# A change to a kernel

A Trainium2 kernel in raw Bass. Each change is traced through the code before it is run; then its result is given, and at the end why.

## The inputs

From the reference program:

~~~python
kernel_name = 'mk_seq_preln_d2_jaxref_r8_4417a1'
~~~

The reference program's inputs, by name, type and shape:

~~~text
L0_attn_x: float32 [2, 1024, 128]
L0_attn_ln1_g: float32 [2, 128]
L0_attn_ln1_b: float32 [2, 128]
L0_attn_ln2_g: float32 [2, 128]
L0_attn_ln2_b: float32 [2, 128]
L0_attn_wq: float32 [2, 128, 128]
L0_attn_bq: float32 [2, 128]
L0_attn_wk: float32 [2, 128, 128]
L0_attn_bk: float32 [2, 128]
L0_attn_wv: float32 [2, 128, 128]
L0_attn_bv: float32 [2, 128]
L0_attn_wo: float32 [2, 128, 128]
L0_attn_w1: float32 [2, 128, 512]
L0_attn_b1: float32 [2, 512]
L0_attn_w2: float32 [2, 512, 128]
L0_ffn_wqkv: float32 [2, 128, 1536]
L0_ffn_q_scale: float32 [2, 64]
L0_ffn_k_scale: float32 [2, 64]
L0_ffn_wo: float32 [2, 512, 128]
L0_ffn_ln_g: float32 [2, 128]
L0_ffn_ln_b: float32 [2, 128]
L0_ffn_w1: float32 [2, 128, 682]
L0_ffn_b1: float32 [2, 682]
L0_ffn_w2: float32 [2, 341, 128]
L0_ffn_b2: float32 [2, 128]
L1_attn_qkv_w: float32 [128, 384]
L1_attn_qkv_b: float32 [384]
L1_attn_rq_w: float32 [128, 32]
L1_attn_rq_b: float32 [32]
L1_attn_rkv_w: float32 [128, 64]
L1_attn_rkv_b: float32 [64]
L1_attn_rout_w: float32 [32, 128]
L1_attn_rout_b: float32 [128]
L1_attn_out_w: float32 [128, 128]
L1_attn_out_b: float32 [128]
L1_attn_gl_w: float32 [8, 1]
L1_attn_gr_w: float32 [8, 1]
L1_ffn_Wr: float32 [128, 64]
L1_ffn_br: float32 [64]
L1_ffn_Wup: float32 [64, 128, 32]
L1_ffn_bup: float32 [64, 32]
L1_ffn_Wgate: float32 [64, 128, 32]
L1_ffn_bgate: float32 [64, 32]
L1_ffn_Wdown: float32 [64, 32, 128]
L1_ffn_bdown: float32 [64, 128]
~~~

## The kernel

This version passes the check below. Parts that the changes do not touch are left out, as marked.

~~~python
from collections import namedtuple
from contextlib import ExitStack
import numpy as np
import concourse.bass as bass
from concourse import mybir
P = 128
T = 2048
SEQ = 1024
NB = T // SEQ
NT = T // P
TPS = SEQ // P
CH = 512
NCH = T // CH
# ... lines 14 to 20 left out
E = 64
EH = 32
GROUP = 64
# ... lines 24 to 36 left out
def build(nc, a, out):
    ctx = ExitStack()
    with ctx, nc.allow_non_contiguous_dma(reason="biases as columns, one element per partition"):
        uses = {}
        def sb(name, shape, dt=F32, stack=ctx):
            uses[name] = uses.get(name, 0) + 1
            return stack.enter_context(nc.sbuf_tensor(name if uses[name] == 1 else f"{name}_{uses[name]}", shape, dt))
        groups = {}
        def sems(phase, names, stack=ctx):
# ... lines 46 to 55 left out
        def chain(eng, sem, base=0):
            count = [0]
            def step(ins):
                count[0] += 1
                ins.then_inc(sem, 1)
                eng.wait_ge(sem, base + count[0])
            return step
        psb = ctx.enter_context(nc.psum_tensor("psb", [P, 8, CH], F32))
        X = sb("X", [P, T])
        H = sb("H", [P, T])
        XL = sb("XL", [P, T])
        ident = sb("ident", [P, P])
# ... lines 68 to 74 left out
        bank = [psb[:, i, :] for i in range(8)]
        def cs(c):
            return slice(c * CH, (c + 1) * CH)
# ... lines 78 to 80 left out
        def layer_norm(tag, src, dst, gain=None, bias=None, loads=None, shift=False, add=None, shifted=None, then=None, squares=None, twice=None, armed=None):
# ... lines 82 to 84 left out
            with ExitStack() as st:
# ... lines 86 to 109 left out
                with nc.Block() as block:
# ... lines 111 to 217 left out
                    def _(dve):
# ... lines 219 to 229 left out
                        def scale(c):
# ... lines 231 to 273 left out
        def full_attention(tag, QH, QL, KH, KL, V, scale, result, bias, loads):
            KB = SEQ // P
            units = [(n, h) for n in range(NT) for h in range(2)]
            NU = len(units)
# ... lines 278 to 573 left out
        def local_maxima(tag, Q, KM, masks, ends, first, MT):
            NG = 2 * NT
            g = scored, maxed, split, turned, moved, cleared = sems("maxima", "scored maxed split turned moved cleared")
            with ExitStack() as st:
                mx = sb(f"{tag}_mx", [P, NT, 4, 4], stack=st)
                parts = sb(f"{tag}_parts", [P, 2, 4, 8, 4], BF16, stack=st)
                rest = sb(f"{tag}_rest", [P, 2, 4, 4], stack=st)
# ... lines 581 to 794 left out
        lg, lb, bo = (sb(f"F_c{n}", [P, 1], stack=fst) for n in range(3))
# ... lines 796 to 840 left out
        with ExitStack() as st:
# ... lines 842 to 864 left out
            armed, = sems("first", "armed")
            ARMED = 16 * (len(attention_weights(0)) + 1)
            loaded, turned, kept, made = sems("start", "loaded turned kept made")
# ... lines 868 to 900 left out
            for l in range(LAYERS):
                with ExitStack() as sa:
# ... lines 903 to 911 left out
                    with ExitStack() as sc:
# ... lines 913 to 942 left out
                        def combine(dve, scale):
                            def rest(n):
# ... lines 945 to 1001 left out
                with ExitStack() as sa:
# ... lines 1003 to 1027 left out
                    def activate(act, finish):
# ... lines 1029 to 1031 left out
                        for u in range(4 * NCH):
# ... lines 1033 to 1035 left out
                            act.activation(sg[:, u % 2, :], bank[u % 4], ACT.Sigmoid, bias=bhs[:, u % 4:u % 4 + 1],
                                           scale=1.702).then_inc(sig_rdy, 1)
# ... lines 1038 to 1063 left out
        with ExitStack() as st:
            layer_norm("n3", X, H, add=H, shifted=XL)
            for l in range(LAYERS):
                with ExitStack() as sa:
# ... lines 1068 to 1074 left out
                    with ExitStack() as sc:
# ... lines 1076 to 1173 left out
                        def activate(act, exp):
                            def stage(n, o):
                                act.activation(hst[:, o, :], hs[:, ds(n * P, P)], ACT.Copy).then_inc(staged, 1)
                            def tile(n, o, first, last):
# ... lines 1178 to 1181 left out
                                act.activation(V[:, ds(n, 1), :, :].rearrange("p o h d -> p (o h d)"), bank[4], ACT.Copy).then_inc(v_kept, 1)
                                if not last:
                                    stage(n + 2, o)
                                act.wait_ge(summed, n + 1)
                                act.activation(rn[:, o, :], rn[:, o, :], ACT.Sqrt).then_inc(rooted, 1)
                            def keep(n):
                                act.wait_ge(turned, n + 1)
                                act.activation(QT[:, :, ds(n * P, P)], bank[5].rearrange("p (j n) -> p j n", n=P), ACT.Copy).then_inc(q_kept, 1)
                                act.activation(KT[:, :, ds(P + n * P, P)], bank[6].rearrange("p (j n) -> p j n", n=P), ACT.Copy).then_inc(k_kept, 1)
# ... lines 1191 to 1212 left out
                g = loaded, drawn, a_rdy, g_rdy, gelu_rdy, hid_out, sum_rdy, added, tabled = sems(
# ... lines 1214 to 1250 left out
                with ExitStack() as sa:
                    gl = sb("F_gl", [P, 2, CH], stack=sa)
                    hb = sb("F_hb", [P, 2, CH], stack=sa)
                    NJ = len(FFN_BLOCKS)
                    NU = NCH * NJ
                    def fetch(sp):
                        if more:
                            issue(sp, drawn, table_parts(l + 1))
                            sp.wait_ge(loaded, issue(sp, loaded, window_weights(l + 1)))
                        else:
                            sp.wait_ge(loaded, issue(sp, loaded, g_weights()))
# ... lines 1262 to 1276 left out
                    def multiply(pe, ready, distribute):
# ... lines 1278 to 1282 left out
                        for u in range(NU):
# ... lines 1284 to 1289 left out
                            pe.matmul(psb[0:m, 2 * (u % 2), :], F_w1[:, FFN_HID + o:FFN_HID + o + m], XL[:, cs(c)], start=True, stop=True).then_inc(g_rdy, 1)
                            pe.matmul(psb[0:m, 2 * (u % 2) + 1, :], F_w1[:, o:o + m], XL[:, cs(c)], start=True, stop=True).then_inc(a_rdy, 1)
# ... lines 1292 to 1299 left out
                    def activate(act, finish):
                        finish(0)
                        act.activation(warm[:], eps[:, 0:1], ACT.Gelu)
                        for u in range(NU):
# ... lines 1304 to 1308 left out
                            act.activation(gl[0:m, u % 2, :], psb[0:m, 2 * (u % 2), :], ACT.Gelu, bias=bag[0:m, 3 + j:4 + j]).then_inc(gelu_rdy, 1)
# ... lines 1310 to 1342 left out
        LH = 4
        LD = LH * DH
        LT = H
        with ExitStack() as st:
            with ExitStack() as sa:
# ... lines 1348 to 1353 left out
                g = loaded, qk_rdy, q_out, k_out, v_rdy, v_out, masked = sems("G1", "loaded qk_rdy q_out k_out v_rdy v_out masked", st)
                def fetch(sp):
                    sp.dma_start(bits[:].bitcast(U16), a["c_bits"]).then_inc(loaded, 16)
                    sp.wait_ge(loaded, 16)
# ... lines 1358 to 1360 left out
                def multiply(pe, ready, distribute):
                    for c in range(NCH):
                        o = 3 * (c % 2)
                        pe.wait_ge(ready, c + 1)
                        for i, out_ in enumerate((q_out, k_out)):
                            if c >= 2:
                                pe.wait_ge(out_, c - 1)
                            pe.matmul(bank[o + i], wqkv[:, i * P:(i + 1) * P], XL[:, cs(c)], start=True, stop=True).then_inc(qk_rdy, 1)
# ... lines 1369 to 1392 left out
                def activate(act, finish):
                    for c in range(NCH):
                        o = 3 * (c % 2)
                        act.wait_ge(qk_rdy, 2 * c + 1)
                        act.activation(QN[:, cs(c)], bank[o], ACT.Identity, bias=bqkv[:, 0:1]).then_inc(q_out, 1)
                        act.wait_ge(qk_rdy, 2 * c + 2)
                        act.activation(KN[:, cs(c)], bank[o + 1], ACT.Identity, bias=bqkv[:, 1:2]).then_inc(k_out, 1)
                        act.wait_ge(v_rdy, c + 1)
                        for j in range(4):
                            own = VM[:, 4 * c + j, :].rearrange("p (h n) -> p h n", h=4)[:, :, 0:P].rearrange("p h (q n) -> p h q n", q=4)[:, :, :, 0:DH]
                            act.activation(own, psb[:, o + 2, j * P:(j + 1) * P].rearrange("p (q h d) -> p h q d", q=4, h=4), ACT.Copy).then_inc(v_out, 1)
# ... lines 1404 to 1420 left out
                g = (rq_rdy, proj, rq_out, keyed, valued, wturned, wkept, composed, settled, emptied, scored, maxed, split, turned, moved, remoted,
                     rescored, exped, mixed, blanked, inverted, latent, rem_rdy, gate_rdy, gate, diff, prod, out_rdy, added) = sems(
# ... lines 1423 to 1430 left out
                rest = sb("G_lrest", [P, 2, NCH, 2, LH], stack=sa)
# ... lines 1432 to 1449 left out
                def multiply(pe, pooled, summed, closed):
                    pe.wait_ge(pooled, 3)
                    pe.wait_ge(summed, 2 * NT - 2)
# ... lines 1453 to 1462 left out
                    pe.wait_ge(summed, 2 * NT)
                    pe.transpose(psb[:, 7, 0:P], wrout[:], ident[:]).then_inc(wturned, 1)
# ... lines 1465 to 1471 left out
                    for f in range(2):
# ... lines 1473 to 1486 left out
                        last.then_inc(scored, 1)
                    for f in range(2):
                        pe.wait_ge(split, 5 * (f + 1))
# ... lines 1490 to 1493 left out
                        last.then_inc(turned, 1)
# ... lines 1495 to 1510 left out
                    for f in range(2):
                        pe.wait_ge(exped, f + 1)
# ... lines 1513 to 1521 left out
                    def remote_gate(c):
                        pe.matmul(bank[c], W23[lane(c), 0:P], LO[lane(c), :], start=False, stop=True, tile_position=(LD * c, 0),
                                  skip_group_check=True).then_inc(gate_rdy, 1)
# ... lines 1525 to 1548 left out
                def activate(act):
                    act.wait_ge(rq_rdy, 1)
                    act.activation(rq[:], bank[4], ACT.Identity, bias=brq[:, 0:1]).then_inc(rq_out, 1)
                    act.wait_ge(wturned, 1)
                    act.activation(wT[:], psb[:, 7, 0:P], ACT.Copy).then_inc(wkept, 1)
                    act.wait_ge(composed, 1)
                    act.activation(W23[:], psb[:, 7, P:3 * P], ACT.Copy)
                    act.activation(bout2[:], psb[:, 7, 3 * P + 1:3 * P + 2], ACT.Identity, bias=bout[:, 0:1])
                    act.activation(cst[:, 0:1], psb[:, 7, 3 * P:3 * P + 1], ACT.Copy).then_inc(settled, 1)
                    act.wait_ge(turned, 1)
                    act.activation(mt[:, part(0)], bank[0][:, part(0)], ACT.Copy).then_inc(moved, 1)
                    for f in range(2):
                        act.wait_ge(rescored, f + 1)
                        act.activation(pr.rearrange("p o (c f x) -> p c f o x", c=NCH, f=2)[:, :, f, :, :],
                                       psb[:, 4 * f:4 * f + 4, :].rearrange("p c (o x) -> p c o x", o=2), ACT.Exp, scale=DH ** -0.5).then_inc(exped, 1)
                    act.activation(warm[:], eps[:, 0:1], ACT.Sigmoid)
                    act.wait_ge(settled, 1)
                    for i, c in enumerate(ORDER):
                        act.wait_ge(gate_rdy, i + 1)
                        act.activation(gt[:, cs(c)], bank[c], ACT.Sigmoid, bias=cst[:, 0:1]).then_inc(gate, 1)
                def side(pool):
                    pool.memset(parts[:], 0.0).then_inc(emptied, 1)
                    pool.wait_ge(emptied, 1)
                    for f in range(2):
                        step = chain(pool, split, 5 * f)
# ... lines 1574 to 1579 left out
                        step(pool.tensor_tensor(rest[:, 0, :, :, :], m, slot[0], ALU.subtract))
                        step(pool.tensor_copy(slot[1], rest[:, 0, :, :, :]))
                        step(pool.tensor_tensor(rest[:, 1, :, :, :], rest[:, 0, :, :, :], slot[1], ALU.subtract))
                        step(pool.tensor_copy(slot[2], rest[:, 1, :, :, :]))
                def combine(dve, close):
# ... lines 1585 to 1591 left out
                    for f in range(2):
                        dve.wait_ge(scored, f + 1)
# ... lines 1594 to 1599 left out
                    dve.wait_ge(turned, 2)
# ... lines 1601 to 1651 left out
        with ExitStack() as st:
            wr = sb("M_wr", [P, E], stack=st)
            br = sb("M_br", [P, E], stack=st)
# ... lines 1655 to 1657 left out
            bu, bg = (sb(f"M_{n}", [P, 3], stack=st) for n in ("bu", "bg"))
# ... lines 1659 to 1663 left out
            def up_weights(b, o):
                return [(wu[:, o, :].rearrange("p (e h) -> p e h", h=EH), a["L1_ffn_Wup"][ds(4 * b, 4)].rearrange("e d h -> d e h")),
                        (wg[:, o, :].rearrange("p (e h) -> p e h", h=EH), a["L1_ffn_Wgate"][ds(4 * b, 4)].rearrange("e d h -> d e h")),
                        (bu[:, o:o + 1], a["L1_ffn_bup"].rearrange("e (h o) -> (e h) o", o=1)[ds(b * P, P), :]),
                        (bg[:, o:o + 1], a["L1_ffn_bgate"].rearrange("e (h o) -> (e h) o", o=1)[ds(b * P, P), :])]
# ... lines 1669 to 1674 left out
                return 16 * len(parts)
            layer_norm("n6", X, XL, loads=lambda sp, sem: issue(
                sp, sem, [(wr[:], a["L1_ffn_Wr"]), (br[:], a["L1_ffn_br"].rearrange("(o e) -> o e", o=1).broadcast_to([P, E])),
                          (qi[:], a["c_ranks"].rearrange("p (o n) -> p o n", o=2)), (tri[:], a["c_before"])] + up_weights(0, 0) + up_weights(1, 1)))
            hall = sb("M_hall", [P, EBLK * T], stack=st)
# ... lines 1680 to 1690 stand in the diff
            half_steps, p = [], 1
            while p < SEQ:
                k = p
                while k:
                    half_steps.append((p, k))
# ... lines 1696 to 1728 stand in the diff
                onesb = sb("M_onesb", [P, 1], BF16, stack=sa)
                onesf = sb("M_onesf", [P, 1], stack=sa)
                fold, carry = centres
                selr = sb("M_selr", [P, 2, P], F32R, stack=sa)
                hb = raw_gates[:, 0:2, :]
                m1 = sb("M_m1", [P, NT], stack=sa)
                G = sb("M_G", [P, NT], stack=sa)
                Gm = sb("M_Gm", [P, NT], stack=sa)
                Gc = sb("M_Gc", [P, NT], stack=sa)
                fewer = sb("M_fewer", [P, NT], stack=sa)
                picks = sb("M_picks", [P, NT], stack=sa)
                need = sb("M_need", [P, 8], stack=sa)
# ... lines 1741 to 1762 stand in the diff
                        for o in range(2):
                            sp.wait_ge(down_n, (2 * i + o - 1) * NCH)
                            issue(sp, down_load[o], down_weights(2 * i + o, o))
                    o = out.rearrange("b (n p) d -> p (b n) d", p=P)
                    for c in range(NCH):
# ... lines 1768 to 1771 left out
                        sp.dma_start(o[:, 4 * c:4 * c + 4, :], H[:, cs(c)].rearrange("p (j n) -> p j n", n=P)).then_inc(stored, 16)
                    sp.wait_ge(stored, 16 * NCH)
                @block.tensor
                def _(pe):
                    def unit(u):
                        b, c = divmod(u, NCH)
                        k = pair_bank[u]
                        if c == 0 and b >= 2:
# ... lines 1780 to 1792 stand in the diff
                            last = pe.matmul(psb[:, h, t * E:(t + 1) * E], XL[:, (h * TPS + t) * P:(h * TPS + t + 1) * P], wr[:], start=True, stop=True)
# ... lines 1794 to 1807 stand in the diff
                            last = pe.transpose(Gb[:, n * P:(n + 1) * P], Gc[:, n:n + 1].broadcast_to([P, P]), ident[:])
                        last.then_inc(spread, 1)
                    for i, m in enumerate(reversed(range(NT))):
                        pe.wait_ge(less, i + 1)
                        for n in range(m + 1, NT):
                            pe.matmul(psb[:, 3, n:n + 1], less_b[:, m % 2, n * P:(n + 1) * P], onesb[:], start=False, stop=False,
                                      skip_group_check=True)
                        pe.wait_ge(tied, i + 1)
                        pe.matmul(psb[:, 3, m:m + 1], tied_b[:, m % 2, :], onesb[:], start=(i == 0), stop=(i == NT - 1),
                                  skip_group_check=True).then_inc(counted, 1)
                        if 1 <= i <= NCH:
                            c = i - 1
                            if c:
                                pe.wait_ge(xkept, c)
                            for j in range(4):
# ... lines 1823 to 1844 stand in the diff
                        pe.wait_ge(hid, u + 1)
                        for j in range(4):
                            last = pe.matmul(psb[:, 4 + c, j * P:(j + 1) * P], hb[:, c % 2, j * P:(j + 1) * P], wd[:, o, :],
                                             start=False, stop=True, skip_group_check=True)
                        last.then_inc(down_n, 1)
                    def pair(i, first):
                        for o in range(2):
                            for c in range(NCH):
# ... lines 1853 to 1855 left out
                                if first and o == 0:
                                    pe.wait_ge(rest, c + 1)
# ... lines 1858 to 1864 left out
                                elif not (first and o == 0):
# ... lines 1866 to 1868 left out
                    def base():
                        pe.wait_ge(loaded, 16 * 6)
                        pe.wait_ge(xkept, NCH)
                        for t in range(NT):
                            if t % 4 == 0:
                                pe.wait_ge(rest, t // 4 + 1)
# ... lines 1875 to 1883 left out
                    down(EBLK * NCH - 1, NCH - 1, 1)
                @block.scalar
                def _(act):
                    def unit(u):
# ... lines 1888 to 1931 stand in the diff
                    with act.Fori(1, PAIRS) as i:
                        for o in range(2):
# ... lines 1934 to 1940 stand in the diff
                        act.activation(H[:, t * P:(t + 1) * P], psb[:, 4, t * P:(t + 1) * P], ACT.Identity,
                                       scale=rden[:, 2 * t:2 * t + 1]).then_inc(inverted, 1)
                @block.gpsimd
                def _(pool):
                    pool.memset(onesf[:], 1.0)
                    pool.memset(onesb[:], 1.0)
                    step = chain(pool, built)
                    step(pool.memset(carry[:], 0.0))
                    for r in range(2):
                        rows = slice(r * E, (r + 1) * E)
# ... lines 1951 to 1976 stand in the diff
                    for h in range(2):
                        dve.wait_ge(logit, h + 1)
                        step(dve.tensor_tensor(halves[h], psb[:, h, :].rearrange("p (t e) -> p t e", e=E),
                                               br[:, :].unsqueeze(1).broadcast_to([P, TPS, E]), ALU.add))
                        step(dve.tensor_reduce(tops[h], halves[h], AX, ALU.max))
                        dve.tensor_tensor(halves[h], halves[h], spreads[h], ALU.subtract).then_inc(shifted, 1)
                    for h in range(2):
# ... lines 1984 to 2015 stand in the diff
                    dve.tensor_reduce(G[:], ranked, AX, ALU.add).then_inc(summed, 1)
                    dve.wait_ge(summed, 1)
                    for h in range(2):
                        for o in range(2):
                            last = dve.tensor_copy(Gc[o * E:(o + 1) * E, h * TPS:(h + 1) * TPS],
# ... lines 2021 to 2028 stand in the diff
                            dve.wait_ge(spread, i // 4 + 1)
                        if i >= 2:
                            dve.wait_ge(counted, i - 1)
                        s = Gc[:, m:m + 1]
                        dve.tensor_scalar(less_b[:, m % 2, m * P:T], Gb[:, m * P:T], s, None, ALU.is_le, ALU.add, accum_out=fewer[:, m:m + 1]).then_inc(less, 1)
                        dve.scalar_tensor_tensor(out=tied_b[:, m % 2, :], in0=Gb[:, m * P:(m + 1) * P], scalar=s, in1=tri[:],
                                                 op0=ALU.is_equal, op1=ALU.mult).then_inc(tied, 1)
                    dve.wait_ge(less, NT)
                    dve.wait_ge(counted, NT)
                    step = chain(dve, rstep)
                    w1, w2, w3 = (FAB[:, i, :] for i in range(3))
                    step(dve.tensor_tensor(picks[:], psb[:, 3, 0:NT], fewer[:], ALU.subtract))
# ... lines 2041 to 2059 stand in the diff
                    for h in range(2):
                        r = slice(h * E, (h + 1) * E)
                        dve.tensor_tensor(FSF[:, h * SEQ:(h + 1) * SEQ], w1[r, :], ST[r, :], ALU.mult).then_inc(chosen, 1)
                    for c in range(NCH):
                        dve.wait_ge(split, c + 1)
                        if c % 2 == 0:
                            dve.wait_ge(chosen, c // 2 + 1)
                        dve.tensor_tensor(FS2[E:P, cs(c)], FSF[:, cs(c)], FS2[0:E, cs(c)], ALU.subtract).then_inc(rest, 1)
                    def pair(i, first):
                        for o in range(2):
                            for c in range(NCH):
# ... lines 2071 to 2073 left out
                                    dve.wait_ge(down_n, u - 1)
                                dve.tensor_tensor(hb[:, c % 2, :], hall[:, ds((2 * i + o) * T + c * CH, CH)], bank[c % 2],
                                                  ALU.mult).then_inc(hid, 1)
                                if first and u == 3:
                                    dve.wait_ge(totalled, 1)
# ... lines 2079 to 2085 stand in the diff
                    dve.wait_ge(xkept, NCH)
                    for t in range(4, NT):
                        if t % 4 == 0:
                            dve.wait_ge(down_n, EBLK * NCH - NCH + t // 4 + 1)
                        dve.scalar_tensor_tensor(out=H[:, t * P:(t + 1) * P], in0=psb[:, 4 + t // 4, t % 4 * P:(t % 4 + 1) * P],
                                                 scalar=rden[:, 2 * t:2 * t + 1], in1=X[:, t * P:(t + 1) * P],
                                                 op0=ALU.mult, op1=ALU.add).then_inc(normed, 1)
def constants():
# ... lines 2094 to 2098 left out
    first, second = np.tile(np.cos(rad), (1, 2)), np.tile(np.sin(rad), (1, 2))
# ... lines 2100 to 2112 left out
    c["c_xpos"] = np.ascontiguousarray(np.stack([x.reshape(TPS, P, 64).transpose(1, 0, 2).reshape(P, TPS * 64) for x in tabs], 1)
                                       .reshape(P, 4 * TPS * 64).astype(f))
# ... lines 2115 to 2136 left out
    parts += [np.where((g < 8) & (l >= 8 * t + g), f(NEG), f(0)) for t in range(TPS) for _ in range(2)]
# ... lines 2138 to 2141 left out
    c["c_select"] = np.tile((np.arange(E)[:, None] == np.arange(E * EH)[None, :] // EH).astype(f), (2, 1))
    c["c_before"] = (np.arange(P)[:, None] < np.arange(P)[None, :]).astype(f)
    i, m = np.arange(P)[:, None], np.arange(NT)[None, :]
    c["c_ranks"] = np.concatenate([NT * (i // E) + m + 1, BUDGET - P * (NT - m) + 0 * i], 1).astype(f)
# ... lines 2146 to 2169 left out
~~~

## The check

Each version is built for the chip and then run in the instruction-level simulator with its race detector on. The run must end, and the outputs must be finite and agree with the reference within bounds. A version can fail by a data race, a semaphore race, a deadlock, NaN or inf, wrong values, a read of memory that it has not written, or a refusal by the build. The simulator fills memory that was never written with NaN and refuses most reads of bytes that still belong to an earlier tile.

## Change 1, to the kernel above

~~~diff
--- before.py
+++ after.py
@@ -1680,11 +1680,11 @@
             SAB = sb("M_SAB", [P, 2, SEQ], stack=st)
             FSF = SAB[0:E, :, :].rearrange("p a n -> p (a n)")
             FS2 = sb("M_FS2", [P, T], F32R, stack=st)
-            g = (loaded, load0, load1, load2, up_rdy, gate_rdy, silu, gated, built, logit, soft, shifted, exped, scored, turned, lower, upper, kept,
-                 compared, ended, summed, spread, less, tied, counted, rstep, folded, chosen, split, rest, copied, joined, xturned, xkept,
+            g = (loaded, load0, load1, load2, up_rdy, gate_rdy, silu, built, logit, soft, shifted, exped, scored, turned, kept,
+                 compared, summed, spread, less, tied, counted, rstep, folded, chosen, split, rest, copied, joined, xturned, xkept,
                  down0, down1, picked, fs_rdy, hid, down_n, totalled, inverted, normed, closed, stored) = sems(
-                "M0", "loaded load0 load1 load2 up_rdy gate_rdy silu gated built logit soft shifted exped scored turned lower upper kept "
-                "compared ended summed spread less tied counted rstep folded chosen split rest copied joined xturned xkept "
+                "M0", "loaded load0 load1 load2 up_rdy gate_rdy silu built logit soft shifted exped scored turned kept "
+                "compared summed spread less tied counted rstep folded chosen split rest copied joined xturned xkept "
                 "down0 down1 picked fs_rdy hid down_n totalled inverted normed closed stored", st)
             load = (load0, load1, load2)
             down_load = (down0, down1)
@@ -1696,33 +1696,30 @@
                     k //= 2
                 p *= 2
             NHS = len(half_steps)
-            ends_to = np.cumsum([0] + [int(k != p) for p, k in half_steps]).tolist()
             full_steps, k = [], SEQ // 2
             while k >= GROUP:
                 full_steps.append(k)
                 k //= 2
-            def views(buf, p, k):
-                if k == p:
-                    v = buf.rearrange("p (b o k) -> p b o k", o=2, k=k)
-                    return v[:, :, 0, :], v[:, :, 1, :], None
-                v = buf.rearrange("p (b w) -> p b w", w=2 * p)
-                m = v[:, :, k:2 * p - k].rearrange("p b (m o k) -> p b m o k", o=2, k=k)
-                n = 2 * p // k
-                e = buf.rearrange("p (b c k) -> p b c k", c=n, k=k)[:, :, 0:n:n - 1, :]
-                return m[:, :, :, 0, :], m[:, :, :, 1, :], e
+            def views(buf, k):
+                v = buf.rearrange("p (m o k) -> p m o k", o=2, k=k)
+                return v[:, :, 0, :], v[:, :, 1, :]
+            def mirrored(buf, k):
+                v = buf.rearrange("p (m o k) -> p m o k", o=2, k=k)
+                return v[:, :, 0, :], v[:, :, 1, ::-1] if k > 1 else v[:, :, 1, :]
             NL = 4
             NU = EBLK * NCH
-            TAIL = 5
-            SLOTS = 12
-            LATE = NHS + 1
-            FIRST = NU - 17
-            pair_bank = [(6, 0, 2, 4)[u % 4] if u < NU - TAIL else 0 for u in range(NU)]
+            DURING, AFTER = 6, 4
+            TAIL = DURING + AFTER
+            SLOTS = 10
+            pair_bank = [(2 if u == 1 else 4 + 2 * (u % 2)) if u < NU - TAIL else 0 for u in range(NU)]
             ahead = [max([v for v in range(u) if pair_bank[v] == pair_bank[u]], default=None) for u in range(NU)]
             with ExitStack() as sa, nc.Block() as block:
                 ST = sb("M_ST", [P, SEQ], stack=sa)
                 FAB = sb("M_FAB", [P, 3, SEQ], stack=sa)
-                raw_gates = sb("M_gates", [P, SLOTS - 6, CH], stack=sa)
-                lg = FAB[:, 2, :].rearrange("p (t e) -> p t e", e=E)
+                raw_gates = sb("M_gates", [P, SLOTS - NCH, CH], stack=sa)
+                lg = FAB[:, 2, :].rearrange("p (t h e) -> p t h e", h=2, e=E)
+                sorting = [psb[:, 2 * i:2 * i + 2, :].rearrange("p a n -> p (a n)") for i in range(2)]
+                sign = sb("M_sign", [P, 1], stack=sa)
                 Gb = psb[:, 4:8, :].rearrange("p a n -> p (a n)")
                 less_b = SAB[:, :, :].rearrange("p a n -> p (a n)").bitcast(BF16).rearrange("p (a n) -> p a n", a=2)
                 tied_b = sb("M_tied", [P, 2, P], BF16, stack=sa)
@@ -1741,22 +1738,15 @@
                 def hall_of(u):
                     b, c = divmod(u, NCH)
                     return hall[:, b * T + c * CH:b * T + (c + 1) * CH]
-                def late_gate(u):
-                    i = u - FIRST
-                    k = i % SLOTS
-                    if k < 4:
-                        return H[:, cs(k)]
-                    return FAB[:, 2, cs(k - 4)] if k < 6 else raw_gates[:, k - 6, :]
-                def wait_read(engine, n):
-                    engine.wait_ge(gated, min(n, FIRST))
-                    if n > FIRST:
-                        engine.wait_ge(copied, n - FIRST)
+                def gate_of(u):
+                    k = u % SLOTS
+                    return H[:, cs(k)] if k < NCH else raw_gates[:, k - NCH, :]
                 @block.sync
                 def _(sp):
                     issue(sp, load[2], up_weights(2, 2))
                     issue(sp, loaded, [(bd[0:E, :], a["L1_ffn_bdown"]), (bd[E:P, :], a["L1_ffn_bdown"])] + down_weights(0, 0) + down_weights(1, 1))
                     for b in range(3, EBLK):
-                        wait_read(sp, (b - 2) * NCH)
+                        sp.wait_ge(copied, (b - 2) * NCH)
                         issue(sp, load[b % 3], up_weights(b, b % 3))
                     sp.wait_ge(loaded, 16 * 6)
                     with sp.Fori(1, PAIRS) as i:
@@ -1780,13 +1770,11 @@
                             pe.wait_ge(load[b % 3], (b // 3 + (b % 3 == 2)) * NL * 16)
                         if ahead[u] is not None:
                             pe.wait_ge(silu, ahead[u] + 1)
-                        elif u == 1:
-                            pe.wait_ge(soft, 3)
-                        elif u:
-                            pe.wait_ge(kept, u - 1)
+                        elif u == 3:
+                            pe.wait_ge(kept, 1)
                         pe.matmul(bank[k], wu[:, b % 3, :], XL[:, cs(c)], start=True, stop=True).then_inc(up_rdy, 1)
                         if ahead[u] is not None:
-                            wait_read(pe, ahead[u] + 1)
+                            pe.wait_ge(copied, ahead[u] + 1)
                         pe.matmul(bank[k + 1], wg[:, b % 3, :], XL[:, cs(c)], start=True, stop=True).then_inc(gate_rdy, 1)
                     for h in range(2):
                         for t in range(TPS):
@@ -1794,14 +1782,14 @@
                         last.then_inc(logit, 1)
                     unit(0)
                     unit(1)
-                    for h in range(2):
-                        pe.wait_ge(scored, h + 1)
+                    pe.wait_ge(scored, 2)
+                    for k in (0, 6):
                         for t in range(TPS):
-                            last = pe.transpose(psb[0:E, 2 + 2 * h + t // 4, (t % 4) * P:(t % 4 + 1) * P], lg[:, h * TPS + t, :], ident[:])
+                            last = pe.transpose(psb[:, k + t // 4, (t % 4) * P:(t % 4 + 1) * P], lg[:, t, :, :].rearrange("p h e -> p (h e)"), ident[:])
                         last.then_inc(turned, 1)
                     for u in range(2, NU - TAIL):
                         unit(u)
-                    wait_read(pe, NU - TAIL)
+                    pe.wait_ge(copied, NU - TAIL)
                     pe.wait_ge(summed, 2)
                     for k in reversed(range(NCH)):
                         for n in range(4 * k, 4 * k + 4):
@@ -1823,22 +1811,21 @@
                                 t = 4 * c + j
                                 last = pe.transpose(psb[:, 2, j * P:(j + 1) * P], X[:, t * P:(t + 1) * P], ident[:])
                             last.then_inc(xturned, 1)
-                        if 7 <= i < 7 + TAIL:
+                        if 7 <= i < 7 + DURING:
                             unit(NU - TAIL + i - 7)
-                    wait_read(pe, NU)
+                    pe.wait_ge(xkept, NCH)
                     pe.wait_ge(built, 6)
                     pe.wait_ge(rstep, 3)
-                    pe.matmul(psb[:, 0, 0:1], fold[:], need[:, 0:1], start=True, stop=True).then_inc(folded, 1)
-                    def idle_products(n):
-                        for _ in range(n):
-                            pe.matmul(bank[1], fold[:], XL[:, 0:CH], start=True, stop=True)
+                    pe.matmul(psb[:, 2, 0:1], fold[:], need[:, 0:1], start=True, stop=True).then_inc(folded, 1)
                     pe.wait_ge(rstep, 7)
-                    pe.matmul(psb[:, 0, 2:3], fold[:], need[:, 3:4], start=True, stop=True).then_inc(folded, 1)
-                    idle_products(2)
+                    pe.matmul(psb[:, 2, 2:3], fold[:], need[:, 3:4], start=True, stop=True).then_inc(folded, 1)
+                    unit(NU - AFTER)
                     pe.wait_ge(rstep, 10)
-                    pe.matmul(psb[:, 0, 4:5], fold[:], need[:, 5:6], start=True, stop=False)
-                    pe.matmul(psb[:, 0, 4:5], carry[:], need[:, 6:7], start=False, stop=True).then_inc(folded, 1)
-                    idle_products(6)
+                    pe.matmul(psb[:, 2, 4:5], fold[:], need[:, 5:6], start=True, stop=False)
+                    pe.matmul(psb[:, 2, 4:5], carry[:], need[:, 6:7], start=False, stop=True).then_inc(folded, 1)
+                    for u in range(NU - AFTER + 1, NU):
+                        unit(u)
+                    pe.wait_ge(copied, NU)
                     def select(u, c, o):
                         pe.matmul(bank[c % 2], selr[:, o, :], FS2[:, cs(c)], start=True, stop=True).then_inc(fs_rdy, 1)
                     def down(u, c, o):
@@ -1888,44 +1875,31 @@
                         b, c = divmod(u, NCH)
                         act.wait_ge(up_rdy, u + 1)
                         act.activation(hall[:, b * T + c * CH:b * T + (c + 1) * CH], bank[pair_bank[u]], ACT.Silu, bias=bu[:, b % 3:b % 3 + 1]).then_inc(silu, 1)
-                        if u >= FIRST:
-                            act.wait_ge(gate_rdy, u + 1)
-                            if u - FIRST >= SLOTS:
-                                act.wait_ge(joined, u - FIRST - SLOTS + 1)
-                            act.activation(late_gate(u), bank[pair_bank[u] + 1], ACT.Identity, bias=bg[:, b % 3:b % 3 + 1]).then_inc(copied, 1)
+                        act.wait_ge(gate_rdy, u + 1)
+                        if u >= SLOTS:
+                            act.wait_ge(joined, u - SLOTS + 1)
+                        act.activation(gate_of(u), bank[pair_bank[u] + 1], ACT.Identity, bias=bg[:, b % 3:b % 3 + 1]).then_inc(copied, 1)
                     for h in range(2):
                         act.wait_ge(shifted, h + 1)
-                        act.activation(lg[:, h * TPS:(h + 1) * TPS, :], lg[:, h * TPS:(h + 1) * TPS, :], ACT.Exp).then_inc(exped, 1)
-                    halves = [psb[0:E, 2 + 2 * h:4 + 2 * h, :].rearrange("p a n -> p (a n)") for h in range(2)]
+                        act.activation(lg[:, :, h, :], lg[:, :, h, :], ACT.Exp).then_inc(exped, 1)
                     unit(0)
-                    act.wait_ge(turned, 1)
-                    act.activation(SAB[0:E, 0, :], halves[0], ACT.Copy).then_inc(lower, 1)
-                    act.activation(ST[0:E, :], halves[0], ACT.Copy).then_inc(kept, 1)
                     unit(1)
-                    act.wait_ge(upper, 1)
-                    act.activation(ST[E:P, :], halves[1], ACT.Copy).then_inc(kept, 1)
-                    unit(2)
-                    for i, (p, k) in enumerate(half_steps):
-                        _, _, e = views(SAB[:, i % 2, :], p, k)
-                        _, _, d = views(SAB[:, 1 - i % 2, :], p, k)
-                        if e is not None:
-                            act.wait_ge(compared, 2 * i)
-                            if ends_to[i]:
-                                act.wait_ge(ended, ends_to[i])
-                            act.activation(d, e, ACT.Copy).then_inc(ended, 1)
-                        unit(i + 3)
-                    for u in range(NHS + 3, NU - TAIL):
+                    act.wait_ge(turned, 2)
+                    act.activation(ST[:, :], psb[:, 6:8, :].rearrange("p a n -> p (a n)"), ACT.Identity, scale=sign[:, 0:1]).then_inc(kept, 1)
+                    for u in range(2, NU - TAIL):
                         unit(u)
                     for c in range(NCH):
                         act.wait_ge(xturned, c + 1)
                         act.activation(X[:, cs(c)], bank[2], ACT.Copy).then_inc(xkept, 1)
-                    for u in range(NU - TAIL, NU):
+                    for u in range(NU - TAIL, NU - AFTER):
                         unit(u)
                     act.wait_ge(built, 6)
                     act.activation(ones2[:], onesf[:, 0:1].broadcast_to([P, 2]), ACT.Copy)
                     act.wait_ge(loaded, 16 * 6)
                     for o in range(2):
                         act.activation(selr[:, o, :], sel[:, o, :], ACT.Copy).then_inc(picked, 1)
+                    for u in range(NU - AFTER, NU):
+                        unit(u)
                     for c in range(NCH):
                         act.wait_ge(chosen, c // 2 + 1)
                         act.activation(FS2[0:E, cs(c)], FSF[:, cs(c)], ACT.Copy).then_inc(split, 1)
@@ -1934,7 +1908,7 @@
                             act.wait_ge(down_load[o], i * 2 * 16)
                             act.wait_ge(fs_rdy, (2 * i + o - 1) * NCH)
                             act.activation(selr[:, o, :], sel[:, o, :], ACT.Copy).then_inc(picked, 1)
-                    act.wait_ge(joined, NU - FIRST)
+                    act.wait_ge(joined, NU)
                     act.wait_ge(inverted, 2)
                     act.wait_ge(down_n, EBLK * NCH - NCH + 1)
                     for t in range(4):
@@ -1951,26 +1925,18 @@
                         for h in range(2):
                             step(pool.tensor_copy(fold[rows, h * E:(h + 1) * E], ident[rows, rows]))
                     pool.tensor_copy(carry[0:E, E:P], ident[0:E, 0:E]).then_inc(built, 1)
-                    pool.wait_ge(spread, 1)
-                    for u in range(FIRST, NU):
-                        pool.wait_ge(copied, u - FIRST + 1)
-                        pool.tensor_tensor(hall_of(u), hall_of(u), late_gate(u), ALU.mult).then_inc(joined, 1)
-                    pool.wait_ge(joined, NU - FIRST)
+                    for u in range(NU):
+                        pool.wait_ge(copied, u + 1)
+                        pool.tensor_tensor(hall_of(u), hall_of(u), gate_of(u), ALU.mult).then_inc(joined, 1)
+                    pool.wait_ge(joined, NU)
                     pool.wait_ge(xkept, 1)
                     pool.wait_ge(inverted, 6)
                     pool.tensor_tensor(H[:, cs(0)], H[:, cs(0)], X[:, cs(0)], ALU.add).then_inc(closed, 1)
                 @block.vector
                 def _(dve):
-                    def unit(u):
-                        if u >= FIRST:
-                            return
-                        b = u // NCH
-                        h = hall_of(u)
-                        dve.wait_ge(silu, u + 1)
-                        dve.wait_ge(gate_rdy, u + 1)
-                        dve.scalar_tensor_tensor(out=h, in0=bank[pair_bank[u] + 1], scalar=bg[:, b % 3:b % 3 + 1], in1=h,
-                                                 op0=ALU.add, op1=ALU.mult).then_inc(gated, 1)
-                    halves = [lg[:, h * TPS:(h + 1) * TPS, :] for h in range(2)]
+                    for h in range(2):
+                        dve.memset(sign[h * E:(h + 1) * E, :], 1.0 - 2.0 * h)
+                    halves = [lg[:, :, h, :] for h in range(2)]
                     tops = [m1[:, h * TPS:(h + 1) * TPS] for h in range(2)]
                     spreads = [t.unsqueeze(2).broadcast_to([P, TPS, E]) for t in tops]
                     step = chain(dve, soft)
@@ -1984,32 +1950,28 @@
                         dve.wait_ge(exped, h + 1)
                         step(dve.tensor_reduce(tops[h], halves[h], AX, ALU.add))
                         step(dve.reciprocal(tops[h], tops[h]))
-                        dve.tensor_tensor(halves[h], halves[h], spreads[h], ALU.mult).then_inc(scored, 1)
-                    dve.wait_ge(turned, 2)
-                    dve.tensor_scalar(SAB[E:P, 0, :], psb[0:E, 4:6, :].rearrange("p a n -> p (a n)"), -1.0, None, ALU.mult).then_inc(upper, 1)
-                    dve.wait_ge(lower, 1)
-                    dve.wait_ge(upper, 1)
+                        if h == 0:
+                            dve.tensor_tensor(halves[h], halves[h], spreads[h], ALU.mult).then_inc(scored, 1)
+                        else:
+                            dve.scalar_tensor_tensor(out=halves[h], in0=halves[h], scalar=-1.0, in1=spreads[h], op0=ALU.mult, op1=ALU.mult).then_inc(scored, 1)
+                    dve.wait_ge(turned, 1)
+                    dve.wait_ge(copied, 2)
                     for i, (p, k) in enumerate(half_steps):
-                        lo, hi, _ = views(SAB[:, i % 2, :], p, k)
-                        dlo, dhi, _ = views(SAB[:, 1 - i % 2, :], p, k)
+                        lo, hi = (mirrored if k == p else views)(sorting[i % 2], k)
+                        dlo, dhi = views(sorting[1 - i % 2], k)
                         if i:
                             dve.wait_ge(compared, 2 * i)
-                        if ends_to[i]:
-                            dve.wait_ge(ended, ends_to[i])
                         dve.tensor_tensor(dlo, lo, hi, ALU.max).then_inc(compared, 1)
                         dve.tensor_tensor(dhi, lo, hi, ALU.min).then_inc(compared, 1)
-                        unit(i)
                     step = chain(dve, compared, 2 * NHS)
                     dve.wait_ge(compared, 2 * NHS)
-                    dve.wait_ge(ended, ends_to[NHS])
-                    step(dve.tensor_scalar(FAB[0:E, 0, :], SAB[E:P, NHS % 2, :], -1.0, None, ALU.mult))
-                    unit(NHS)
-                    dve.tensor_tensor(FAB[0:E, 1, :], SAB[0:E, NHS % 2, :], FAB[0:E, 0, :], ALU.max)
-                    step(dve.tensor_tensor(FAB[E:P, 1, :], SAB[0:E, NHS % 2, :], FAB[0:E, 0, :], ALU.min))
+                    runs = sorting[NHS % 2]
+                    step(dve.tensor_scalar(FAB[0:E, 0, :], runs[E:P, :], -1.0, None, ALU.mult))
+                    dve.tensor_tensor(FAB[0:E, 1, :], runs[0:E, :], FAB[0:E, 0, :], ALU.max)
+                    step(dve.tensor_tensor(FAB[E:P, 1, :], runs[0:E, :], FAB[0:E, 0, :], ALU.min))
                     for i, k in enumerate(full_steps):
-                        lo, hi, _ = views(FAB[:, 1 - i % 2, :], k, k)
-                        dlo, dhi, _ = views(FAB[:, i % 2, :], k, k)
-                        unit(LATE + i)
+                        lo, hi = views(FAB[:, 1 - i % 2, :], k)
+                        dlo, dhi = views(FAB[:, i % 2, :], k)
                         dve.tensor_tensor(dlo, lo, hi, ALU.max)
                         step(dve.tensor_tensor(dhi, lo, hi, ALU.min))
                     ranked = FAB[:, 1 - len(full_steps) % 2, :].rearrange("p (q n) -> p q n", n=GROUP)
@@ -2021,8 +1983,6 @@
                                                    G[h * E:(h + 1) * E, :].rearrange("p (m o) -> p m o", o=2)[:, :, o])
                     last.then_inc(summed, 1)
                     dve.tensor_reduce(Gm[:], ranked, AX, ALU.min)
-                    for u in range(LATE + len(full_steps), FIRST):
-                        unit(u)
                     dve.wait_ge(built, 6)
                     for i, m in enumerate(reversed(range(NT))):
                         if i % 4 == 0:
@@ -2041,19 +2001,18 @@
                     step(dve.tensor_tensor(picks[:], picks[:], qi[:, 1, :], ALU.is_lt))
                     step(dve.tensor_reduce(need[:, 0:1], picks[:], AX, ALU.add))
                     dve.wait_ge(folded, 1)
-                    step(dve.tensor_copy(need[:, 1:2], psb[:, 0, 0:1]))
+                    step(dve.tensor_copy(need[:, 1:2], psb[:, 2, 0:1]))
                     step(dve.scalar_tensor_tensor(out=picks[:], in0=qi[:, 0, :], scalar=need[:, 1:2], in1=Gm[:], op0=ALU.is_equal, op1=ALU.mult))
                     step(dve.tensor_scalar(need[:, 2:3], need[:, 1:2], 0.0, BIG, ALU.is_equal, ALU.mult))
                     step(dve.tensor_reduce(need[:, 3:4], picks[:], AX, ALU.add))
                     dve.wait_ge(folded, 2)
-                    step(dve.tensor_tensor(need[:, 4:5], need[:, 2:3], psb[:, 0, 2:3], ALU.add))
+                    step(dve.tensor_tensor(need[:, 4:5], need[:, 2:3], psb[:, 2, 2:3], ALU.add))
                     dve.wait_ge(kept, 2)
                     step(dve.tensor_scalar(w2, ST[:, :], need[:, 4:5], None, ALU.is_equal, ALU.add, accum_out=need[:, 6:7]))
                     step(dve.tensor_scalar(w1, ST[:, :], need[:, 4:5], None, ALU.is_gt, ALU.add, accum_out=need[:, 5:6]))
-                    dve.wait_ge(joined, NU - FIRST)
                     step(dve.tensor_tensor_scan(w3, onesf[:, 0:1].broadcast_to([P, SEQ]), w2, 0.0, ALU.mult, ALU.add))
                     dve.wait_ge(folded, 3)
-                    step(dve.scalar_tensor_tensor(out=need[:, 0:1], in0=need[:, 1:2], scalar=float(GROUP), in1=psb[:, 0, 4:5],
+                    step(dve.scalar_tensor_tensor(out=need[:, 0:1], in0=need[:, 1:2], scalar=float(GROUP), in1=psb[:, 2, 4:5],
                                                   op0=ALU.mult, op1=ALU.subtract))
                     step(dve.scalar_tensor_tensor(out=w3, in0=w3, scalar=need[:, 0:1], in1=w2, op0=ALU.is_le, op1=ALU.mult))
                     step(dve.tensor_tensor(w1, w1, w3, ALU.add))
@@ -2079,7 +2038,9 @@
                                     dve.tensor_scalar(rden[:], psb[:, 2, 0:2 * NT], 1e-6, None, ALU.add).then_inc(inverted, 1)
                                     dve.wait_ge(inverted, 1)
                                     dve.reciprocal(rden[:], rden[:]).then_inc(inverted, 1)
+                    dve.wait_ge(joined, NU - SLOTS + 2)
                     pair(0, True)
+                    dve.wait_ge(joined, NU)
                     with dve.Fori(1, PAIRS) as i:
                         pair(i, False)
                     dve.wait_ge(inverted, 2)
~~~

### Trace

1. Hunks in order.
- Semaphores: `gated`, `lower`, `upper` and `ended` leave the "M0" list; `kept` stays.
- Geometry: `views` loses its ends part and `mirrored` arrives with a `::-1` view. `DURING, AFTER = 6, 4`, `TAIL` = 10, `SLOTS` = 10, and `pair_bank` becomes 4/6 alternating, 2 for u == 1, 0 for the tail. `raw_gates` has 6 slots. `lg` becomes (t h e). `sorting` is PSUM banks 0-1 and 2-3, and `sign` is new.
- Gates: `gate_of(u)` uses H for slots 0-3 and `raw_gates` for 4-9. sync waits on `copied`.
- PE: unit waits on `silu`/`copied`, or on `kept` 1 for u == 3. Transposes go to banks 0-1 and 6-7. Fold products move from bank 0 to bank 2, and the last four units are woven among them.
- ACT: every gate is copied, and one ST activation replaces two.
- Pool: joins all units.
- DVE: sorts in PSUM, its gate units are gone, and `need` reads come from bank 2. The wait on `joined` moves to before `pair`.

2. Numbers. E*EH = 2048 gives EBLK = 16 blocks of 128, so NU = 64. `half_steps`: p = 1..512 is ten values with 1+2+...+10 = 55 entries, so NHS = 55. `full_steps` = 512, 256, 128, 64. Tail units are 54..63, of which 54..59 run at i = 7..12 and 60..63 run after.

3. First units. Logits fill banks 0 and 1. Unit 0 uses 4/5 and unit 1 uses 2/3. After `pe.wait_ge(scored, 2)` DVE has read the logits, so transposes into 0-1 are free, and 6-7 are untouched until then. Unit 2 uses bank 4 with ahead 0, guarded by `silu` 1 and `copied` 1. Unit 3 uses bank 6 with no ahead, so `elif u == 3: pe.wait_ge(kept, 1)` holds it until ACT has read banks 6-7 into ST. These bank reuses are ordered.

4. Sort start. Does step 0 write banks 2-3 while unit 1 still occupies them? `dve.wait_ge(copied, 2)` comes after ACT's silu read of bank 2 and its gate read of bank 3, ScalarE being a strict FIFO. The source needs `turned` 1, which is also waited on. PE writes only 4-7 for units 2..53, so no engine meets DVE in banks 0-3.

5. Sort values. Transposing `lg[:, t, :, :]` puts h*64+e on the partitions. The second half is stored negated by the `scalar=-1.0` instruction, and ST undoes that with `sign` = 1, -1. For k == p, `mirrored` pairs lo with the reversed hi, which leaves two bitonic runs, and the later steps clean them all in descending order. After 55 steps the result is in `sorting[1]`. Negating `runs[E:P]` into FAB gives an ascending partner for the descending lower half, which the maximum and minimum then split. The algebra holds.

6. Are the sort operands legal? `dve.tensor_tensor(dlo, lo, hi, ALU.max)` has lo and hi both in PSUM. The PSUM page of the Trainium skill says a VectorE instruction may take at most one tensor input from PSUM; with two, the second reads as zeros with no error. On silicon this would spoil every sort. Whether the build refuses it or the simulator imitates it is not shown, so this stays an open hazard.

7. `sign` is written by two DVE memsets without an increment. ACT reads it after `turned` 2, which follows `scored` 2 from later DVE instructions behind several chained waits on DVE. The memsets come ahead of those in the FIFO, so the first read has its data.

8. Gate slots. Unit 10 reuses slot 0 after `joined` 1, since u-SLOTS+1 = 1. Unit 63 uses slot 3 after `joined` 54. `hb` overlays raw slots 0-1, which are gate slots 4 and 5 with last users 54 and 55. `dve.wait_ge(joined, NU - SLOTS + 2)` is 56, which covers both. Pool multiplies hall[u] after `copied` u+1, which follows silu u on the same engine.

9. Tail banks. Unit 54 writes bank 0 without an ahead. PE passed `summed` 2 before, and that follows the sort. `pe.wait_ge(copied, NU - TAIL)` = 54 clears 4-7 before Gb is spread. Fold products in bank 2 follow `xkept` 4, so ACT has finished with the transposed X. Bank 3 holds the counts, a separate bank.

10. Removed increments. The two old ACT lines writing `ST[0:E, :]` and `ST[E:P, :]` each did `.then_inc(kept, 1)`, total 2. The new single line `act.activation(ST[:, :], ... scale=sign[:, 0:1]).then_inc(kept, 1)` runs once, total 1. The waits: PE's is now `kept` 1. DVE's, in the unchanged context, is `dve.wait_ge(kept, 2)`, just before `step(dve.tensor_scalar(w2, ST[:, :], ...))`.

11. Could something else raise `kept` to 2? The printed code of sync, Pool, DVE, PE and ACT shows no other increment of the M0 `kept`. The "start" phase's `kept` comes from a separate `sems` call. The left-out lines of this block lie in the sync store loop, in `pair`/`base` on PE and in `pair` on DVE. DVE's lie after the wait in program order. PE reaches its own only after `pe.wait_ge(rstep, 10)`. Sync's stand in the final output loop, behind its `down_n` waits in the Fori.

12. Count `rstep`. Subtract 1, is_lt 2, reduce 3 (PE gives folded 1). Copy 4, equal 5, scalar 6, reduce 7 (PE gives folded 2). Add 8. Then comes the wait on `kept` 2 with the value stuck at 1. Steps 9 and 10 never issue, so PE stays at `rstep` 10 after unit 60. ACT finishes unit 60 and stays at `up_rdy` 62. Pool stays at `copied` 62. Sync waits on `down_n`, which PE never raises. Every engine is stopped on each schedule.

13. Ranking. The missing second `kept` increment is certain, independent of timing, and stops the run before any output. The two-PSUM-input sort could surface as a refusal or as wrong values, but that depends on unseen tool behaviour. No race was found before the stop. Forecast: a deadlock with DVE waiting for `kept` 2.

Verdict before the run: it deadlocks (chance of passing: 3 in 100).

### Result

The version was refused by the build.

~~~text
AssertionError: tensor_tensor: in0 and in1 cannot both be in PSUM; an instruction reads at most one non-scalar input from PSUM (copy one to SBUF first)
  line 2128, in kernel: build(nc, args, out)
  line 1935, in build: @block.vector
  line 1964, in _: dve.tensor_tensor(dlo, lo, hi, ALU.max).then_inc(compared, 1)
~~~

## Trying a fix

Step 6 found this fault: in `dve.tensor_tensor(dlo, lo, hi, ALU.max)` at line 1964, in0 and in1 are `lo` and `hi`, views of one PSUM `sorting` buffer. The patch moves both buffers to SBUF, the first filled by a copy. Step 10's missing second `kept` increment needs its wait lowered.

~~~diff
--- before.py
+++ after.py
@@ -1719,5 +1719,5 @@
                 raw_gates = sb("M_gates", [P, SLOTS - NCH, CH], stack=sa)
                 lg = FAB[:, 2, :].rearrange("p (t h e) -> p t h e", h=2, e=E)
-                sorting = [psb[:, 2 * i:2 * i + 2, :].rearrange("p a n -> p (a n)") for i in range(2)]
+                sorting = [SAB[:, i, :] for i in range(2)]
                 sign = sb("M_sign", [P, 1], stack=sa)
                 Gb = psb[:, 4:8, :].rearrange("p a n -> p (a n)")
@@ -1956,5 +1956,5 @@
                             dve.scalar_tensor_tensor(out=halves[h], in0=halves[h], scalar=-1.0, in1=spreads[h], op0=ALU.mult, op1=ALU.mult).then_inc(scored, 1)
                     dve.wait_ge(turned, 1)
-                    dve.wait_ge(copied, 2)
+                    step(dve.tensor_copy(sorting[0], psb[:, 0:2, :].rearrange("p a n -> p (a n)")))
                     for i, (p, k) in enumerate(half_steps):
                         lo, hi = (mirrored if k == p else views)(sorting[i % 2], k)
@@ -2008,5 +2008,5 @@
                     dve.wait_ge(folded, 2)
                     step(dve.tensor_tensor(need[:, 4:5], need[:, 2:3], psb[:, 2, 2:3], ALU.add))
-                    dve.wait_ge(kept, 2)
+                    dve.wait_ge(kept, 1)
                     step(dve.tensor_scalar(w2, ST[:, :], need[:, 4:5], None, ALU.is_equal, ALU.add, accum_out=need[:, 6:7]))
                     step(dve.tensor_scalar(w1, ST[:, :], need[:, 4:5], None, ALU.is_gt, ALU.add, accum_out=need[:, 5:6]))
~~~

All 55 steps now read and write SBUF, and the copy has one PSUM input. It takes `soft` from 8 to 9, and no printed wait on `soft` outside its chain remains. `SAB` is already allocated, and `less_b` and `FSF` overlay it only after the sort. PE reuses banks 0-1 after `summed` 2. `kept` reaches 1, so the deadlock goes. The main risk is the untested `::-1` view, first built at k = 2; a tight bound or unseen line weighs less. Chance of passing: 80 in 100.

The patched version passed the check.

The run confirms that the three edits together pass the check, with the `::-1` view built; it tests no edit alone, and nothing was run on a chip. The patch cures the fault by giving the sort SBUF operands. It gives up sorting in PSUM, one part of the change, and adds a copy out of banks 0-1. Banks 2-3 now stand idle after unit 1 until the X transposes and the counts, though `pair_bank` still keeps units 2 to 53 off them.

## Why change 1 failed

The rule that decides is on the Trainium skill's PSUM page: a VectorE instruction may take at most one tensor input from PSUM. Before the change the sort read both operands from `SAB`, in SBUF, and PSUM entered only as the single tensor source of the copy and the negation that filled `SAB`.

The second fault falls under another rule: a wait for at least a count passes only if the increments that can come before it add up to that count. Merging two increments of 1 into one increment of 1 lowers the largest count that a wait on that semaphore may ask for.

On a chip. The build refuses this version, so no program exists and nothing reaches a chip.

The trace in hindsight. Step 6 reached the offending line and cited the right rule, but left it as "an open hazard" because builder behaviour was "not shown". Step 13 then ranked it below the deadlock, so its forecast of a deadlock was wrong: the version never ran. The check lists a refusal by the build among its failures, and a build comes before any run. `sorting` is built from `psb`, so the violation was certain and had to rank first.

The second fault, in steps 10 to 12, agrees with the printed code. It was masked by the refusal and never run on its own. The patched version waits with `dve.wait_ge(kept, 1)` and passes, which fits those steps but does not test them apart.

To carry over. When a change moves a VectorE working buffer from SBUF to PSUM, check each two-input instruction on it for two tensor inputs in PSUM, and rank a certain operand violation ahead of any fault that needs the program to run.
